# A change to a kernel

A Trainium2 kernel in raw Bass. Each change is traced through the code before it is run; then its result is given, and at the end why.

## The inputs

From the reference program:

~~~python
kernel_name = 'mk_gps_d1_gnn_r16_cf8a9a'
~~~

The reference program's inputs, by name, type and shape:

~~~text
x: float32 [6250, 256]
src: int32 [100000]
dst: int32 [100000]
L0_gnn_W1: float32 [256, 256]
L0_gnn_b1: float32 [256]
L0_gnn_W2: float32 [256, 256]
L0_gnn_b2: float32 [256]
L0_mix_Wq: float32 [256, 256]
L0_mix_Wkv: float32 [512, 256]
L0_mix_Wproj: float32 [256, 256]
L0_mix_bproj: float32 [256]
L0_ffn_Wr: float32 [256, 8]
L0_ffn_br: float32 [8]
L0_ffn_ln_g: float32 [8, 256]
L0_ffn_ln_b: float32 [8, 256]
L0_ffn_W1: float32 [8, 256, 1024]
L0_ffn_b1: float32 [8, 1024]
L0_ffn_W2: float32 [8, 1024, 256]
L0_ffn_b2: float32 [8, 256]
~~~

## The kernel

This version passes the check below. Parts that the changes do not touch are left out, as marked.

~~~python
import concourse.bass as bass
from concourse import mybir
from contextlib import ExitStack
F32 = mybir.dt.float32
F32R = mybir.dt.float32r
I32 = mybir.dt.int32
U16 = mybir.dt.uint16
BF16 = mybir.dt.bfloat16
ALU = mybir.AluOpType
ACT = mybir.ActivationFunctionType
AX = mybir.AxisListType
DVE_ENGINE, PE_ENGINE, SP_ENGINE = mybir.EngineType.DVE, mybir.EngineType.PE, mybir.EngineType.SP
P = 128
N, D, E = 6250, 256, 100000
NT = -(-N // P)
TAIL = N - (NT - 1) * P
ET = -(-E // P)
EPAD = ET * P - E
PAD_DST = 1 << 14
SPI = 17
STEPS = NT * SPI
# ... lines 22 to 24 left out
BLOCKS = NT + STEPS - (ET + NT - 1)
PAIRS = BLOCKS // 2
assert BLOCKS % 2 == 0 and PAIRS % 2 == 0
SG = -(-STEPS // P)
# ... lines 29 to 38 left out
FT = (2 * N + NX * (TS - 1)) // TS
SC = FT * TS // P
DUMP = FT * TS
FAR = 1 << 13
assert N <= FAR
# ... lines 44 to 51 left out
SP_P, SP_W = 125, 800
assert SP_P * SP_W == E
XCH = 7
XIN = NT // XCH
assert NT % XCH == 0
# ... lines 57 to 61 left out
def gps_layer(nc, x, src, dst, wqkv, wproj, bproj, gw1, gb1, gw2, gb2, wr, br, wide, vectors, out):
    whole = ExitStack()
    sems = {}
    def sem(name):
        if name not in sems:
            sems[name] = nc.alloc_semaphore(name=name)
        return sems[name]
# ... lines 69 to 76 left out
    def sb(ctx, name, shape, dt=F32):
        return ctx.enter_context(nc.sbuf_tensor(name, shape, dt))
# ... lines 79 to 82 left out
    def link(eng, s, ins):
        tallies[s] = tallies.get(s, 0) + 1
        ins.then_inc(sem(s), 1)
        eng.wait_ge(sem(s), tallies[s])
    e_dst = dram("edges_dst", [ET * P, 1], I32)
    e_src = dram("edges_src", [ET * P, 1], I32)
# ... lines 89 to 95 left out
    def by_turn(eng, body):
        body(0, 0, True)
        body(1, 1, True)
        with eng.Fori(1, NT // 2) as n:
# ... lines 100 to 102 left out
    with whole, nc.allow_non_contiguous_dma("a few columns of one word"):
        node = sb(whole, "node", [P, BLOCKS, D])
# ... lines 105 to 115 left out
        slot_row = sb(whole, "slot_row", [P, SC], I32)
        slot_sum = sb(whole, "slot_sum", [P, SC], I32)
        slot_pick = sb(whole, "slot_pick", [P, SC, 2])
        which_i = sb(whole, "which_i", [1, FT], I32)
# ... lines 120 to 126 left out
        srcs = sb(steps_ctx, "srcs", [P, ET], I32)
# ... lines 128 to 133 left out
        nmr0 = sb(steps_ctx, "nmr0", [P, NT])
        GP = (STEPS - 1) // 4
        assert GP * 4 >= ET + NT - 1
        pre_ctx = ExitStack()
        first = sb(pre_ctx, "first", [P, SG], I32)
        tile_no = sb(pre_ctx, "tile_no", [P, SG])
        s_no = sb(pre_ctx, "s_no", [P, SG])
        iota_s = sb(pre_ctx, "iota_s", [P, SG * P])
        s_no2 = sb(pre_ctx, "s_no2", [P, 2, 4])
        iota_k = sb(pre_ctx, "iota_k", [P, NT])
        ident_b = sb(pre_ctx, "ident_b", [P, P], BF16)
        ones_b = sb(pre_ctx, "ones_b", [P, 1], BF16)
        def first_of_tiles(eng, edges, name):
            mid = edges[P * P:P * P * (SG - 1)].rearrange("(g p w) -> p g w", p=P, w=P)
            end = (ET - 1) * P
            eng.dma_start(first[1:P, 0:1], edges[P:P * P].rearrange("(p w) -> p w", w=P)[:, 0:1]).then_inc(sem(name), 16)
            eng.dma_start(first[:, 1:SG - 1, None], mid[:, :, 0:1]).then_inc(sem(name), 16)
            eng.dma_start(first[0:ET - 1 - (SG - 1) * P, SG - 1:SG],
# ... lines 152 to 157 stand in the diff
            s_pm = sb(ph, "s_pm", [SP_P, SP_W], I32)
            b_i = sb(ph, "b_i", [SP_P, SP_W + 1], I32)
            b_f = sb(ph, "b_f", [SP_P, SP_W + 1])
            mask = sb(ph, "mask", [SP_P, SP_W])
            scan = sb(ph, "scan", [SP_P, SP_W])
            onesr = sb(ph, "onesr", [SP_P, SP_W])
            rank = sb(ph, "rank", [SP_P, SP_W])
            rank_i = sb(ph, "rank_i", [SP_P, SP_W], I32)
            tri = sb(ph, "tri", [P, P])
            bcur = sb(ph, "bcur", [SP_P, 1])
            base = sb(ph, "base", [SP_P, 1])
            shift = sb(ph, "shift", [SP_P, 1])
            viol = sb(ph, "viol", [SP_P, 1])
            flag = sb(ph, "flag", [1, 1], I32)
            padd = sb(ph, "padd", [1, EPAD], I32)
            pads = sb(ph, "pads", [1, EPAD], I32)
            ps = banks(ph, 2)
            with nc.Block() as block:
                @block.sync
                def _(sp):
                    sp.dma_start(d_pm[:, 0:SP_W], dst.rearrange("(p w) -> p w", w=SP_W)).then_inc(sem("dpm"), 16)
                    sp.wait_ge(sem("edge_mem"), 4)
                    with nc.allow_non_contiguous_dma("one word per row of edges"):
                        sp.dma_start(d_pm[0:SP_P - 1, SP_W:SP_W + 1],
                                     dst.rearrange("(p w) -> p w", w=SP_W)[1:SP_P, 0:1]).then_inc(sem("dpm_next"), 16)
                        first_of_tiles(sp, dst, "first")
                    sp.dma_start(e_dst[0:E, :].rearrange("(a b) o -> a (b o)", a=32),
                                 dst.rearrange("(a b) -> a b", a=32)).then_inc(sem("copy_d"), 16)
                    sp.dma_start(e_dst[E:ET * P, :].rearrange("n o -> o n"), padd[:, :]).then_inc(sem("copy_d"), 16)
# ... lines 187 to 194 stand in the diff
                    pool.memset(ident[:, :], 0.0).then_inc(sem("consts"), 1)
                    pool.memset(onesr[:, :], 1.0).then_inc(sem("consts"), 1)
                    pool.memset(valid[:, :], 1.0).then_inc(sem("consts"), 1)
                    pool.memset(hmask[:, :, :], 1.0).then_inc(sem("consts"), 1)
                    pool.iota(iota_n[:, :], pattern=[[1, P]], base=0, channel_multiplier=0,
                              allow_small_or_imprecise_dtypes=True).then_inc(sem("consts"), 1)
                    pool.iota(tile_no[:, :], pattern=[[P, SG]], base=0, channel_multiplier=1,
                              allow_small_or_imprecise_dtypes=True).then_inc(sem("consts"), 1)
                    pool.wait_ge(sem("consts"), 7)
# ... lines 204 to 207 left out
                    pool.affine_select(out=valid[:, :], in_=valid[:, :], compare_op=ALU.is_gt, fill=0.0, base=N,
# ... lines 209 to 211 left out
                    pool.affine_select(out=tile_no[:, :], in_=tile_no[:, :], compare_op=ALU.is_gt, fill=float(PAD_DST), base=ET,
# ... lines 213 to 217 left out
                    pool.memset(ones_b[:, :], 1.0).then_inc(sem("consts"), 1)
                    pool.iota(iota_s[:, :], pattern=[[1, SG * P]], base=0, channel_multiplier=0,
                              allow_small_or_imprecise_dtypes=True).then_inc(sem("prep_c"), 1)
                    pool.iota(s_no[:, :], pattern=[[P, SG]], base=0, channel_multiplier=1,
                              allow_small_or_imprecise_dtypes=True).then_inc(sem("prep_c"), 1)
                    pool.iota(s_no2[:, :, :], pattern=[[P, 2], [GP, 4]], base=0, channel_multiplier=1,
                              allow_small_or_imprecise_dtypes=True).then_inc(sem("prep_c"), 1)
                    pool.iota(iota_k[:, :], pattern=[[1, NT]], base=0, channel_multiplier=0,
                              allow_small_or_imprecise_dtypes=True).then_inc(sem("prep_c"), 1)
# ... lines 227 to 232 stand in the diff
                        with pool.Fori(0, SP_W) as j:
                            pool.tensor_copy(b_i[:, 0:1], rank_i[:, bass.ds(j, 1)]).then_inc(sem("ord_col"), 1)
                            pool.tensor_copy(b_i[:, 1:2], d_pm[:, bass.ds(j, 1)]).then_inc(sem("ord_col"), 1)
                            pool.tensor_copy(b_i[:, 2:3], s_pm[:, bass.ds(j, 1)]).then_inc(sem("ord_col"), 1)
                            pool.wait_ge(sem("ord_col"), j * 3 + 3)
                            pool.nop(nofuse=True)
                            pool.indirect_dma_start(e_dst, bass.IndirectOffsetOnAxis(ap=b_i[:, 0:1], axis=0),
                                                    b_i[:, 1:2], None).then_inc(sem("ord_dma"), 16)
                            pool.indirect_dma_start(e_src, bass.IndirectOffsetOnAxis(ap=b_i[:, 0:1], axis=0),
# ... lines 242 to 248 left out
                def _(v):
                    v.memset(padd[:, :], PAD_DST).then_inc(sem("edge_mem"), 1)
                    v.memset(pads[:, :], 0).then_inc(sem("edge_mem"), 1)
                    v.memset(d_pm[:, SP_W:SP_W + 1], PAD_DST).then_inc(sem("edge_mem"), 1)
# ... lines 253 to 255 left out
                    v.memset(node[:, NT - 1:BLOCKS, :], 0.0).then_inc(sem("tail0"), 1)
                    v.wait_ge(sem("dpm"), 16)
                    v.wait_ge(sem("dpm_next"), 16)
                    link(v, "ord", v.tensor_scalar(b_i[:, :], d_pm[:, :], 7, None, ALU.arith_shift_right))
                    link(v, "ord", v.tensor_tensor(mask[:, :], b_i[:, 0:SP_W], b_i[:, 1:SP_W + 1], ALU.is_gt))
# ... lines 261 to 265 left out
                    with v.If(unordered > 0):
                        link(v, "ord2", v.tensor_scalar(b_f[:, :], b_i[:, :], float(NT - 1), None, ALU.min))
# ... lines 268 to 272 left out
                        with v.Fori(0, NT) as b:
                            n = b * per + done
                            v.tensor_scalar(mask[:, :], b_f[:, 0:SP_W], bcur[:, :], None, ALU.is_equal).then_inc(sem("ord2"), 1)
# ... lines 276 to 278 left out
                            v.tensor_copy(viol[:, :], scan[:, SP_W - 1:SP_W]).then_inc(sem("ord_tot"), 1)
# ... lines 280 to 290 left out
                def _(t):
                    t.wait_ge(sem("consts"), 15)
                    t.wait_ge(sem("viol"), 1)
                    t.matmul(ps[0][0:1, 0:1], viol[:, :], ones[0:SP_P, 0:1], start=True, stop=True).then_inc(sem("viol_sum"), 1)
                    t.wait_ge(sem("flag"), 1)
                    unordered = t.value_load(flag[0:1, 0:1], min_val=0, max_val=1)
                    with t.If(unordered > 0):
                        with t.Fori(0, NT) as b:
                            t.wait_ge(sem("ord_tot"), b + 1)
                            t.matmul(ps[0][0:SP_P, 0:1], tri[0:SP_P, 0:SP_P], viol[:, :], start=True, stop=True)
                            t.matmul(ps[1][0:SP_P, 0:1], ones[0:SP_P, 0:SP_P], viol[:, :], start=True, stop=True).then_inc(sem("ord_sum"), 1)
        LO, HI = 32, P // 32
        CNT_P = (P, GP - P)
        SCOL = HI * 4
        with ExitStack() as ph:
            ctx_name[0] = "prep"
            tb_i = sb(ph, "tb_i", [P, SG], I32)
            tb = sb(ph, "tb", [P, SG])
            before = sb(ph, "before", [P, SG, SG * P], BF16)
            t_i = sb(ph, "t_i", [P, SG], I32)
# ... lines 311 to 313 left out
            rows_i = sb(ph, "rows_i", [P, 2, SG, P], I32)
            rows_b = sb(ph, "rows_b", [P, SG, P], BF16)
            rows_f = sb(ph, "rows_f", [P, SG, P])
            z_i = sb(ph, "z_i", [P, STEPS - 1], I32)
            hi_i = sb(ph, "hi_i0", [P, STEPS - 1], I32)
            lo_b = sb(ph, "lo_b", [P, STEPS - 1], BF16)
            hi_b = sb(ph, "hi_b", [P, STEPS - 1], BF16)
            hi_hot = sb(ph, "hi_hot", [P, HI, STEPS - 1], BF16)
            lo_flat = acc[:, :].bitcast(BF16)
            lo_hot = lo_flat.rearrange("p (l s) -> p l s", l=LO)
            hi_flat = hi_hot[:, :, :].rearrange("p h s -> p (h s)")
            cnt_s = sb(ph, "cnt_s", [P, SCOL, GP], BF16)
# ... lines 326 to 341 left out
            def count_out(eng, c, lo, hi, op):
                eng.wait_ge(sem("counted"), c + 1)
                op(cnt_s[:, :, lo:hi], ps[:, lo * SCOL:hi * SCOL].rearrange("q (p c) -> q c p", c=SCOL)
                   ).then_inc(sem(f"cnt_{c}"), 1)
            with nc.Block() as block:
                @block.sync
                def _(sp):
                    full = ET // P * P
                    sp.wait_ge(sem("copy_s"), 32)
                    sp.dma_start(rows_i[:, 1, 0:SG - 1, :], e_src_rows[0:full, :].rearrange("(g p) w -> p g w", p=P)
                                 ).then_inc(sem("rows_s"), 16)
                    sp.dma_start(rows_i[0:ET - full, 1, SG - 1, :], e_src_rows[full:ET, :]).then_inc(sem("rows_s"), 16)
                    sp.wait_ge(sem("word_i"), 6)
                    with nc.allow_non_contiguous_dma("small"):
# ... lines 356 to 361 stand in the diff
                    sp.dma_start(w_proj[:, :, :], wproj.rearrange("(c p) n -> p c n", p=P)).then_inc(sem("weights"), 16)
                    for i, (w, b) in enumerate(((gw1, gb1), (gw2, gb2))):
                        sp.dma_start(w_g[i][:, :, :], w.rearrange("(c p) n -> p c n", p=P)).then_inc(sem("weights"), 16)
                        sp.dma_start(b_g[i][:, :], b[None, :].to_broadcast([P, D])).then_inc(sem("weights"), 16)
                    sp.dma_start(b_proj[:, :], bproj[None, :].to_broadcast([P, D])).then_inc(sem("weights"), 16)
                    with nc.allow_non_contiguous_dma("small"):
                        sp.dma_start(w_r[:, :, :], wr.rearrange("(c p) n -> p c n", p=P)).then_inc(sem("weights"), 16)
                        sp.dma_start(b_r[:, :], br[None, :].to_broadcast([P, NX])).then_inc(sem("weights"), 16)
                    sp.wait_ge(sem("words"), 16)
                    sp.wait_ge(sem("weights"), 9 * 16)
                    for c in range(XIN):
                        sp.wait_ge(sem("scaled_v"), (c + 1) * len(SCALE_V))
                        sp.wait_ge(sem("scaled_a"), (c + 1) * len(SCALE_A))
                        sp.dma_start(table[0][c * XCH * P:(c + 1) * XCH * P, :].rearrange("(t p) d -> p t d", p=P),
                                     accv[:, c * XCH:(c + 1) * XCH, :]).then_inc(sem("tab0"), 16)
                    sp.wait_ge(sem("tab0"), XIN * 16)
                @block.gpsimd
                def _(pool):
                    pool.wait_ge(sem("copy_d"), 32)
                    for g in range(SG):
                        pool.wait_ge(sem("t_i"), g + 1)
                        at = bass.IndirectOffsetOnAxis(ap=t_i[:, g:g + 1], axis=0)
                        pool.indirect_dma_start(rows_i[:, 0, g, :], None, e_dst_rows, at).then_inc(sem("rows_d"), 16)
                    pool.wait_ge(sem("counted"), 2)
                    pool.memset(acc[:, NT * D:BLOCKS * D], 0.0).then_inc(sem("acc_tail"), 1)
                @block.vector
                def _(v):
# ... lines 389 to 391 left out
                    link(v, "prp", v.scalar_tensor_tensor(tb[:, :], tb_i[:, :], float(NT - 1), tile_no[:, :], ALU.min, ALU.add))
                    def tiles_before(g):
                        lo = max(g - 1, 0) * P
                        v.tensor_scalar(before[:, g, lo:SG * P], iota_s[:, lo:SG * P], tb[:, g:g + 1], None,
                                        ALU.is_ge).then_inc(sem("before"), 1)
# ... lines 397 to 406 left out
                    for k in range(2):
                        v.tensor_scalar(word_i[:, 0, :, k], t_i[:, :], 1.0, None, ALU.add).then_inc(sem("word_i"), 1)
                        v.tensor_scalar(word_i[:, 1, :, k], b_s[:, :], float(D), None, ALU.mult).then_inc(sem("word_i"), 1)
                        v.tensor_copy(word_i[:, 2, :, k], tb[:, :]).then_inc(sem("word_i"), 1)
                    link(v, "prp", v.tensor_scalar(b_128[:, :], b_s[:, :], float(P), None, ALU.mult))
# ... lines 412 to 415 left out
                    for c, n in enumerate(CNT_P):
                        v.wait_ge(sem("b_s2"), c + 1)
                        v.tensor_tensor(bind[0:n, c, :, :], iota_k[0:n, None, :].to_broadcast([n, 4, NT]),
                                        b_s2[0:n, c, :, None].to_broadcast([n, 4, NT]), ALU.is_equal).then_inc(sem("bind"), 1)
                    def means(lo, hi):
                        for c in range(lo, hi):
                            v.wait_ge(sem(f"x_in{c}"), 16)
                            if c == XIN - 1:
                                v.wait_ge(sem("x_last"), 16)
                            for t in range(c * XCH, (c + 1) * XCH):
                                v.bn_stats(stat[:, t, :], node[:, t, :]).then_inc(sem("stat"), 1)
                    means(0, 2)
                    v.wait_ge(sem("rows_d"), SG * 16)
                    for g in range(SG):
                        v.tensor_scalar(rows_b[:, g, :], rows_i[:, 0, g, :], b_128[:, g:g + 1], float(P),
                                        ALU.subtract, ALU.min).then_inc(sem("rows_b"), 1)
                    for j, (lo, hi) in enumerate(((0, 4 * P), (4 * P, STEPS - 1))):
                        v.wait_ge(sem("rows_t"), j + 1)
                        v.tensor_copy(z_i[:, lo:hi], ps_dst[:, lo:hi]).then_inc(sem("z_i"), 1)
                    v.wait_ge(sem("z_i"), 2)
                    v.tensor_scalar(hi_i[:, :], z_i[:, :], 5, None, ALU.arith_shift_right).then_inc(sem("hi_i"), 1)
# ... lines 437 to 448 stand in the diff
                    v.tensor_tensor(gap[:, :], stat[:, :, 1], stat[:, :, 4], ALU.subtract).then_inc(sem("gap"), 1)
                    v.tensor_tensor(sq[:, :], stat[:, :, 2], stat[:, :, 5], ALU.add).then_inc(sem("sq"), 1)
                    v.wait_ge(sem("gap"), 1)
                    v.scalar_tensor_tensor(gap[:, :], gap[:, :], float(D) / 4.0, gap[:, :], ALU.mult, ALU.mult).then_inc(sem("gap"), 1)
                    v.wait_ge(sem("gap"), 2)
                    v.wait_ge(sem("sq"), 1)
                    link(v, "prp", v.tensor_tensor(sq[:, :], sq[:, :], gap[:, :], ALU.add))
                    v.tensor_scalar(rstd0[:, :], sq[:, :], 1.0 / D, LN_EPS, ALU.mult, ALU.add).then_inc(sem("var"), 1)
                    count_out(v, 0, 0, 64, v.tensor_copy)
# ... lines 458 to 472 left out
                    for c in range(XIN):
                        for k in SCALE_V:
                            i = c * XCH + k
                            v.tensor_scalar(accv[:, i, :], node[:, i, :], by_x[:, i:i + 1], by_1[:, i:i + 1], ALU.mult, ALU.add
                                            ).then_inc(sem("scaled_v"), 1)
                @block.tensor
                def _(t):
                    for s in range(SG):
                        t.wait_ge(sem("before"), s + 1)
# ... lines 482 to 485 left out
                    for c, n in enumerate(CNT_P):
                        for q in range(4):
                            s = q * GP + c * P
# ... lines 489 to 495 left out
                        t.wait_ge(sem("rows_b"), g + 1)
                        ins = t.matmul(ps_dst[:, g * P:(g + 1) * P], rows_b[:, g, :], ident_b[:, :], start=True, stop=True)
                        if g % 4 == 3 or g == SG - 1:
                            ins.then_inc(sem("rows_t"), 1)
                    t.wait_ge(sem("rows_f"), 2)
                    for g in range(SG):
                        n = min(P, ET - g * P)
                        ins = t.transpose(ps_src[:, g * P:g * P + n], rows_f[0:n, g, :], ident[0:n, 0:n])
                        if g % 4 == 3 or g == SG - 1:
# ... lines 505 to 512 stand in the diff
                            ins.then_inc(sem("counted"), 1)
                    t.wait_ge(sem("b_s2"), 2)
                    for c, n in enumerate(CNT_P):
                        t.wait_ge(sem(f"cnt_{c}"), 2)
                        for g in range(4):
                            for h in range(HI):
                                ins = t.matmul(ps_tp[c][0:n, g * P + h * LO:g * P + (h + 1) * LO],
                                               cnt_s[:, h * 4 + g, c * P:c * P + n], ident_b[:, g:P:4], start=True, stop=True)
                        ins.then_inc(sem("cnt_tp"), 1)
                    t.wait_ge(sem("bind"), 2)
                    for c, n in enumerate(CNT_P):
                        t.wait_ge(sem("cnt_t"), c + 1)
                        for g in range(4):
                            ins = t.matmul(ps_deg, cnt_t[0:n, c, g, :], bind[0:n, c, g, :],
                                           start=(c == 0 and g == 0), stop=(c == 1 and g == 3))
# ... lines 528 to 540 stand in the diff
                    a.wait_ge(sem("hi_i"), 1)
                    a.activation(hi_b[:, :], hi_i[:, :], ACT.Copy).then_inc(sem("hi_b"), 1)
                    a.wait_ge(sem("rows_s"), 32)
                    n = ET % P
                    a.activation(rows_f[:, 0:SG - 1, :], rows_i[:, 1, 0:SG - 1, :], ACT.Copy).then_inc(sem("rows_f"), 1)
                    a.activation(rows_f[0:n, SG - 1, :], rows_i[0:n, 1, SG - 1, :], ACT.Copy).then_inc(sem("rows_f"), 1)
                    for j, (lo, hi) in enumerate(((0, 4 * P), (4 * P, ET))):
                        a.wait_ge(sem("rows_t"), j + 3)
                        a.activation(srcs[:, lo:hi], ps_src[:, lo:hi], ACT.Copy).then_inc(sem("srcs"), 1)
# ... lines 550 to 552 left out
                    count_out(a, 1, 160, GP, lambda to, of: a.activation(to, of, ACT.Copy))
                    a.wait_ge(sem("cnt_tp"), 2)
                    a.wait_ge(sem("cnt_t"), 1)
                    a.activation(cnt_t[0:GP - P, 1, :, :].rearrange("p g d -> p (g d)"), ps_tp[1][0:GP - P, :], ACT.Copy
# ... lines 557 to 560 left out
                    for c in range(XIN):
                        for k in SCALE_A:
                            i = c * XCH + k
                            a.activation(accv[:, i, :], node[:, i, :], ACT.Identity, scale=by_x[:, i:i + 1], bias=by_1[:, i:i + 1]
                                         ).then_inc(sem("scaled_a"), 1)
        pre_ctx.close()
# ... lines 567 to 574 left out
        def steps_until_free(n):
            _, regs = nc.values_load_multi_w_load_instructions(
# ... lines 577 to 592 left out
        def four_selects(v, layer, s):
            v.tensor_tensor(sel[:, s % SELS:s % SELS + FOUR, :], iota_n[:, None, :].to_broadcast([P, FOUR, P]),
                            dloc[:, s:s + FOUR, None].to_broadcast([P, FOUR, P]), ALU.is_equal
                            ).then_inc(sem(f"selected{layer}"), 1)
        def blocks_of(s):
            _, regs = nc.values_load_multi_w_load_instructions(
# ... lines 599 to 601 left out
        def tiles_of(s):
            _, regs = nc.values_load_multi_w_load_instructions(
# ... lines 604 to 645 left out
        with ExitStack() as ph:
# ... lines 647 to 657 left out
            with nc.Block() as block:
                @block.sync
                def _(sp):
                    tiles_here(sp, 0)
                @block.gpsimd
                def _(pool):
                    gathers(pool, 0, rows)
                @block.scalar
                def _(a):
                    def one(i, is_first):
                        if not is_first:
                            a.wait_ge(sem("m_xt_ps"), i)
                        a.activation(xc[:, :], tile(node, i), ACT.Identity, scale=rstd0[:, bass.ds(i, 1)],
                                     bias=nmr0[:, bass.ds(i, 1)]).then_inc(sem("m_xc"), 1)
                        a.wait_ge(sem("m_xt_ps"), i + 1)
                        a.activation(xt[:, :, :].rearrange("p c n -> p (c n)"), ps_t[:, 0:KC * P], ACT.Copy
                                     ).then_inc(sem("m_xt"), 1)
                        a.wait_ge(sem("m_qkv"), i + 1)
                        if not is_first:
                            a.wait_ge(sem("m_k"), i)
                        a.activation(eq[:, :], ps_q[:, :], ACT.Exp).then_inc(sem("m_exp"), 1)
                        if not is_first:
                            a.wait_ge(sem("m_kv"), i)
                        a.activation(vv[:, :], ps_v[:, 0:D], ACT.Copy).then_inc(sem("m_v"), 1)
                    for i in range(NT):
                        one(i, i == 0)
                @block.vector
                def _(v):
                    def between(i, k):
                        is_first = i == 0
                        if k == 8:
                            v.wait_ge(sem("m_exp"), i + 1)
                            v.tensor_scalar(eq[:, :], eq[:, :], 1.0, None, ALU.min).then_inc(sem("m_min"), 1)
                            v.wait_ge(sem("m_min"), i + 1)
                            v.wait_ge(sem("m_xt_ps"), i + 1)
                            v.scalar_tensor_tensor(tile(node, i), ps_q[:, 0:D], 0.0, eq[:, 0:D],
                                                   ALU.max, ALU.add).then_inc(sem("m_q"), 1)
                            if not is_first:
                                v.wait_ge(sem("m_kv"), i)
                            v.scalar_tensor_tensor(qk[:, :], ps_q[:, D:2 * D], 0.0, eq[:, D:2 * D],
                                                   ALU.max, ALU.add).then_inc(sem("m_k"), 1)
                    vector_steps(v, 0, between)
                    v.wait_ge(sem("m_closed"), 1)
                    for c in range(KC):
                        v.tensor_tensor(ctx_q[:, c, 0:P].rearrange("p (h d) -> p h d", d=HD),
                                        ps_c[:, c * P:(c + 1) * P].rearrange("p (h d) -> p h d", d=HD),
                                        hmask[:, c, 4 * c:4 * c + 4, None].to_broadcast([P, 4, HD]), ALU.mult
                                        ).then_inc(sem("ctx"), 1)
                        v.tensor_scalar(ks_h[:, c, :], hmask[:, c, :], ps_k[:, c:c + 1], None, ALU.mult
                                        ).then_inc(sem("ctx"), 1)
                @block.tensor
                def _(t):
# ... lines 710 to 712 left out
                    def between(i, k):
# ... lines 714 to 721 left out
                        if k == 3:
# ... lines 723 to 726 left out
                            for lo, n, to in ((0, 2 * D, ps_q), (2 * D, D, ps_v)):
                                for c in range(KC):
                                    ins = t.matmul(to[:, 0:n], xt[:, c, :], w_qkv[:, c, lo:lo + n],
# ... lines 730 to 745 left out
        def slots(eng, body, lag=LAG):
# ... lines 747 to 750 left out
            with eng.Fori(2, PAIRS // 2 - 1) as turn_no:
# ... lines 752 to 755 left out
        def later(eng, name, count, n, d):
            if not isinstance(n, int) or n - d >= 0:
                eng.wait_ge(sem(name), count)
# ... lines 759 to 821 left out
        with ExitStack() as ph:
# ... lines 823 to 827 left out
            with nc.Block() as block:
                @block.sync
                def _(sp):
                    def body(n, q, has):
                        if has(2):
                            sp.wait_ge(sem("c_u0"), n - 1)
                            sp.dma_start(table[1][bass.ds((n - 2) * 2 * P, 2 * P), :].rearrange("(h p) d -> p h d", p=P),
                                         pair(accv, n - 2)).then_inc(sem("tab1"), 16)
                    slots(sp, body)
                    sp.wait_ge(sem("tab1"), PAIRS * 16)
                @block.gpsimd
                def _(pool):
                    def body(n, q, has):
                        if has(2):
                            pool.wait_ge(sem("c_h0"), n - 1)
                            pool.tensor_tensor(pair(accv, n - 2), hh[q][:, :].rearrange("p (h d) -> p h d", h=2),
                                               dis[:, bass.ds((n - 2) * 2, 2), None].to_broadcast([P, 2, D]), ALU.mult
                                               ).then_inc(sem("c_u0"), 1)
                    slots(pool, body)
                @block.tensor
                def _(t):
                    t.wait_ge(sem("ctx"), 2 * KC)
                    for c in range(KC):
                        ins = t.matmul(ps_m[:, c * D:(c + 1) * D], ctx_q[:, c, 0:P], w_proj[:, c, :], start=True, stop=True)
                    ins.then_inc(sem("ctx_w"), 1)
                    conv_tensor(t, 0)
                @block.scalar
                def _(a):
                    a.wait_ge(sem("ctx_w"), 1)
                    a.activation(ctx_q[:, :, :].rearrange("p c o -> p (c o)"), ps_m[:, :], ACT.Copy).then_inc(sem("ctx_s"), 1)
                    conv_scalar(a, 0)
                @block.vector
                def _(v):
                    slots(v, lambda n, q, has: conv_vector(v, 0, n, q, has))
        with ExitStack() as ph:
# ... lines 863 to 877 left out
            with nc.Block() as block:
                @block.sync
                def _(sp):
                    tiles_here(sp, 1)
                @block.gpsimd
                def _(pool):
                    gathers(pool, 1, rows)
                @block.scalar
                def _(a):
                    def loads(i, is_first):
# ... lines 888 to 891 left out
                        else:
                            a.wait_ge(sem("a_xzero"), 1)
                            a.dma_start(xb[0:TAIL, :], x[i * P:N, :]).then_inc(sem("a_x"), 16)
# ... lines 895 to 897 left out
                    def one(i, is_first):
                        if not is_first:
                            a.wait_ge(sem("a_t"), i)
                        a.activation(qc[:, :], tile(node, i), ACT.Copy).then_inc(sem("a_qc"), 1)
# ... lines 902 to 927 left out
                def _(v):
                    def between(i, k):
# ... lines 930 to 933 left out
                        if k == 5:
# ... lines 935 to 941 left out
                            v.tensor_tensor(qd[:, :].rearrange("p (h d) -> p h d", d=HD),
                                            tile(node, i).rearrange("p (h d) -> p h d", d=HD),
# ... lines 944 to 949 left out
                        if k == TURN - 2:
# ... lines 951 to 953 left out
                            v.tensor_tensor(tile(node, i), xb[:, :], b_proj[:, :], ALU.add).then_inc(sem("a_xadd"), 1)
                            v.wait_ge(sem("a_xadd"), i + 1)
                            v.wait_ge(sem("a_mix"), i + 1)
                            v.tensor_tensor(tile(node, i), tile(node, i), mixb[:, :], ALU.add).then_inc(sem("a_node"), 1)
                    vector_steps(v, 1, between)
                @block.tensor
                def _(t):
# ... lines 961 to 993 left out
        with ExitStack() as ph:
# ... lines 995 to 1000 left out
            n_hi = 2 * XCH * SC
            hi_hot = [flat_work[:, q * n_hi:(q + 1) * n_hi].rearrange("p (u s) -> p u s", s=SC) for q in range(2)]
            lo_hot = [sb(ph, f"lo_hot{q}", [P, 2, XCH, P], F32R) for q in range(2)]
            hi_id = [sb(ph, f"hi_id{q}", [P, 2, XCH, SC], F32R) for q in range(2)]
            pos_i, hi_i, lo_i = (sb(ph, n, [P, 2, NT], I32) for n in ("pos_i", "hi_i", "lo_i"))
            hi_c = sb(ph, "hi_c", [P, XIN, 2 * XCH])
            lo_c = sb(ph, "lo_c", [P, XIN, 2 * XCH])
# ... lines 1008 to 1031 left out
            n_i = sb(ph, "n_i", [P, NX], I32)
# ... lines 1033 to 1039 left out
            with nc.Block() as block:
                @block.sync
                def _(sp):
                    for c in range(XIN):
                        n = XCH - (c == XIN - 1)
                        sp.wait_ge(sem("c_u1"), -(-(c + 1) * XCH // 2))
                        sp.dma_start(out[c * XCH * P:(c * XCH + n) * P, :].rearrange("(t p) d -> p t d", p=P),
                                     node[:, c * XCH:c * XCH + n, :]).then_inc(sem("f_sums"), 16)
                    sp.dma_start(out[(NT - 1) * P:N, :], node[0:TAIL, NT - 1, :]).then_inc(sem("f_sums"), 16)
                    sp.wait_ge(sem("c_u1"), PAIRS)
                    sp.dma_start(rows_x[0:1, :], acc[0:1, (BLOCKS - 2) * D:(BLOCKS - 2) * D + DX]).then_inc(sem("f_rows"), 16)
                    sp.wait_ge(sem("f_w"), 3)
                    for c in range(XIN):
                        sp.wait_ge(sem("f_xn2"), (c + 1) * XCH)
                        sp.dma_start(rows_x[1 + c * XCH * P:1 + (c + 1) * XCH * P, :].rearrange("(t p) d -> p t d", p=P),
                                     xnv[:, c * XCH:(c + 1) * XCH, :]).then_inc(sem("f_rows"), 16)
                    sp.wait_ge(sem("f_sums"), (XIN + 1) * 16)
                    sp.wait_ge(sem("f_rows"), (XIN + 1) * 16)
                @block.gpsimd
                def _(pool):
# ... lines 1060 to 1076 left out
                    pool.affine_select(out=dumpp[:, :, :], in_=dumpp[:, :, :], compare_op=ALU.is_ge, fill=0.0, base=-N,
                                       pattern=[[0, 2], [P, NT]], channel_multiplier=1).then_inc(sem("f_c"), 1)
                    def body(n, q, has):
                        if has(2):
# ... lines 1081 to 1083 left out
                            pool.tensor_tensor(xs[q][:, :, :], pair(node, n - 2),
# ... lines 1085 to 1088 left out
                            pool.tensor_tensor(pair(node, n - 2), pair(node, n - 2),
# ... lines 1090 to 1093 left out
                def _(a):
# ... lines 1095 to 1109 left out
                    with a.Fori(0, XIN) as c:
                        for k in range(XCH):
                            i = c * XCH + k
                            a.activation(dense(xnv[:, bass.ds(i, 1), 0:D]), tile(node, i), ACT.Identity, scale=both[:, bass.ds(i, 1)],
                                         bias=nmr[:, bass.ds(i, 1)]).then_inc(sem("f_xn2"), 1)
                    a.wait_ge(sem("f_ids"), 1)
                    for c in range(XIN):
# ... lines 1117 to 1119 left out
                        for k in range(XCH):
                            i = c * XCH + k
                            a.activation(hi_id[c % 2][:, :, k, :],
                                         hi_hot[c % 2][:, k::XCH, :], ACT.Copy, scale=ids[:, i:i + 1]
                                         ).then_inc(sem("f_hid"), 1)
                @block.tensor
                def _(t):
# ... lines 1127 to 1152 left out
                    for c in range(XIN):
                        t.wait_ge(sem("f_lot"), c + 1)
                        t.wait_ge(sem("f_hid"), (c + 1) * XCH)
                        for k in range(XCH):
                            for j in range(2):
                                ins = t.matmul(ps_z[j][:, 0:SC], lo_hot[c % 2][:, j, k, :], hi_id[c % 2][:, j, k, :],
                                               start=(c == 0 and k == 0), stop=(c == XIN - 1 and k == XCH - 1),
# ... lines 1160 to 1162 left out
                def _(v):
# ... lines 1164 to 1180 left out
                    link(v, "f_v", v.scalar_tensor_tensor(gap[:, :], gap[:, :], float(D) / 4.0, gap[:, :], ALU.mult, ALU.mult))
# ... lines 1182 to 1210 left out
                    for j in range(2):
                        link(v, "f_v", v.tensor_reduce(top[:, j, :], ea[:, :, :], AX.X, ALU.max))
                        link(v, "f_v", v.tensor_tensor(eb[:, :, :], ea[:, :, :], b8(top[:, j, :]), ALU.is_equal))
                        link(v, "f_v", v.tensor_tensor(eb[:, :, :], eb[:, :, :], b49(rev[:, :]), ALU.mult))
                        link(v, "f_v", v.tensor_reduce(small[:, :], eb[:, :, :], AX.X, ALU.max))
                        link(v, "f_v", v.tensor_tensor(oh[j][:, :, :], eb[:, :, :], b8(small[:, :]), ALU.is_equal))
# ... lines 1217 to 1234 left out
                    link(v, "f_v", v.tensor_scalar(n_f[:, :], incl[:, :, NT - 1], float(TS - 1), None, ALU.add))
# ... lines 1236 to 1243 left out
                    v.tensor_scalar(which_i[:, :], which[:, :], 1.0, float(-1), ALU.mult, ALU.add).then_inc(sem("f_which"), 1)
# ... lines 1245 to 1256 left out
                    v.tensor_copy(hi_c[:, :, :].rearrange("p c (j t) -> p j c t", j=2),
                                  hi_i[:, :, :].rearrange("p j (c t) -> p j c t", c=XIN)).then_inc(sem("f_hi"), 1)
                    link(v, "f_v", v.tensor_scalar(lo_i[:, :, :], pos_i[:, :, :], P - 1, None, ALU.bitwise_and))
                    link(v, "f_v", v.tensor_copy(lo_c[:, :, :].rearrange("p c (j t) -> p j c t", j=2),
                                                 lo_i[:, :, :].rearrange("p j (c t) -> p j c t", c=XIN)))
                    v.wait_ge(sem("f_hi"), 1)
                    for c in range(XIN):
                        if c >= 2:
                            v.wait_ge(sem("f_hid"), (c - 1) * XCH)
                        v.tensor_tensor(hi_hot[c % 2][:, :, :], places[:, None, 0:SC].to_broadcast([P, 2 * XCH, SC]),
                                        hi_c[:, c, :, None].to_broadcast([P, 2 * XCH, SC]), ALU.is_equal).then_inc(sem("f_hot"), 1)
                        if c >= 2:
                            v.wait_ge(sem("f_inv"), c - 1)
                        v.tensor_tensor(lo_hot[c % 2][:, :, :, :].rearrange("p j t l -> p (j t) l"),
                                        places[:, None, :].to_broadcast([P, 2 * XCH, P]),
                                        lo_c[:, c, :, None].to_broadcast([P, 2 * XCH, P]),
                                        ALU.is_equal).then_inc(sem("f_lot"), 1)
                    v.wait_ge(sem("f_inv"), XIN)
# ... lines 1275 to 1281 left out
                    link(v, "f_v", v.scalar_tensor_tensor(slot_no[:, :], slot_any[:, :], float(MID), slot_no[:, :],
                                                          ALU.mult, ALU.add))
                    v.tensor_copy(slot_row[:, :], slot_no[:, :])
                    link(v, "f_v", v.tensor_scalar(slot_any[:, :], slot_no[:, :], 0.0, float(2 * FAR), ALU.is_equal, ALU.mult))
                    link(v, "f_v", v.scalar_tensor_tensor(slot_sum[:, :], slot_no[:, :], -1.0, slot_any[:, :], ALU.add, ALU.add))
        acc_ctx.close()
        with ExitStack() as ph:
# ... lines 1289 to 1295 left out
            g_row = [sb(ph, f"g_row{i}", [P, 2], I32) for i in range(2)]
            g_sum = [sb(ph, f"g_sum{i}", [P, 2], I32) for i in range(2)]
# ... lines 1298 to 1306 left out
            def pairs(eng, body, peeled=1):
                body(0, 0, True, False)
                body(1, 1, True, False)
                with eng.Fori(1, FT // 2 - peeled) as n:
# ... lines 1311 to 1318 left out
            with nc.Block() as block:
                @block.sync
                def _(sp):
# ... lines 1322 to 1353 left out
                def _(a):
                    def scaled(n, q, is_first):
                        a.wait_ge(sem(f"load_{q}"), (n - q) * 24 + 48)
                        a.wait_ge(sem("e_t"), n + 1)
                        if not (is_first and q == 0):
                            a.wait_ge(sem("e_xs"), n * 2)
                        for c in range(KC):
                            a.activation(xe[:, c, :], ps_x[:, c * TS:(c + 1) * TS], ACT.Identity,
                                         scale=vec[q][:, O_G + c:O_G + c + 1], bias=vec[q][:, O_B + c:O_B + c + 1]
                                         ).then_inc(sem("e_xe"), 1)
                    def one(n, q, is_first, is_last):
                        for m in range(HC):
                            a.wait_ge(sem("e_h"), n * HC + m + 1)
                            if not (is_first and q == 0 and m < 4):
                                a.wait_ge(sem("e_hs"), (n * HC + m - 3) * 2)
                            a.activation(hr[:, m % 4, :], ps_h[m % 4][:, 0:TS], ACT.Gelu,
                                         bias=vec[q][:, O_B1 + m:O_B1 + m + 1]).then_inc(sem("e_g"), 1)
                        if not is_last:
                            scaled(n + 1, 1 - q, is_first and q == 0)
                    scaled(0, 0, True)
                    pairs(a, one)
                @block.vector
                def _(v):
# ... lines 1377 to 1410 left out
                def _(pool):
# ... lines 1412 to 1428 left out
                    def one(n, q, is_first, is_last):
# ... lines 1430 to 1440 left out
                        for h in range(2):
                            pool.indirect_dma_start(out, bass.IndirectOffsetOnAxis(ap=g_sum[q][:, h:h + 1], axis=0),
                                                    ys[q][:, h, :], None, bounds_check=N - 1, oob_is_err=False,
# ... lines 1444 to 1452 left out
                def _(t):
# ... lines 1454 to 1489 left out
def _layout(inputs):
# ... lines 1491 to 1502 left out
    return {
        "x": f["x"], "src": f["src"], "dst": f["dst"],
# ... lines 1505 to 1510 left out
def kernel(**inputs):
# ... lines 1512 to 1518 left out
    out = nc.dram_tensor("out", (N, D), F32, kind="ExternalOutput").ap()
# ... lines 1520 to 1522 left out
~~~

## The check

Each version is built for the chip and then run in the instruction-level simulator with its race detector on. The run must end, and the outputs must be finite and agree with the reference within bounds. A version can fail by a data race, a semaphore race, a deadlock, NaN or inf, wrong values, a read of memory that it has not written, or a refusal by the build. The simulator fills memory that was never written with NaN and refuses most reads of bytes that still belong to an earlier tile.

## Change 1, to the kernel above

~~~diff
--- before.py
+++ after.py
@@ -152,6 +152,10 @@
                           edges[(SG - 1) * P * P:end].rearrange("(p w) -> p w", w=P)[:, 0:1]).then_inc(sem(name), 16)
             eng.dma_start(first[ET - 1 - (SG - 1) * P:ET - (SG - 1) * P, SG - 1:SG],
                           edges[end:end + 1].rearrange("(p w) -> p w", w=1)).then_inc(sem(name), 16)
+        def load_x(eng, c):
+            n = XCH - (c == XIN - 1)
+            eng.dma_start(node[:, c * XCH:c * XCH + n, :],
+                          x[c * XCH * P:(c * XCH + n) * P, :].rearrange("(t p) d -> p t d", p=P)).then_inc(sem(f"x_in{c}"), 16)
         with ExitStack() as ph:
             ctx_name[0] = "order"
             d_pm = sb(ph, "d_pm", [SP_P, SP_W + 1], I32)
@@ -187,8 +191,10 @@
                     sp.dma_start(e_src[0:E, :].rearrange("(a b) o -> a (b o)", a=32),
                                  src.rearrange("(a b) -> a b", a=32)).then_inc(sem("copy_s"), 16)
                     sp.dma_start(e_src[E:ET * P, :].rearrange("n o -> o n"), pads[:, :]).then_inc(sem("copy_s"), 16)
-                    sp.dma_start(s_pm[:, :], src.rearrange("(p w) -> p w", w=SP_W)).then_inc(sem("spm"), 16)
-                    sp.wait_ge(sem("spm"), 16)
+                @block.scalar
+                def _(a):
+                    a.wait_ge(sem("dpm"), 16)
+                    load_x(a, 0)
                 @block.gpsimd
                 def _(pool):
                     pool.memset(ones[:, :], 1.0).then_inc(sem("consts"), 1)
@@ -227,6 +233,7 @@
                     pool.wait_ge(sem("flag"), 1)
                     unordered = pool.value_load(flag[0:1, 0:1], min_val=0, max_val=1)
                     with pool.If(unordered > 0):
+                        pool.dma_start(s_pm[:, :], src.rearrange("(p w) -> p w", w=SP_W)).then_inc(sem("spm"), 16)
                         for s, n in (("copy_d", 32), ("copy_s", 32), ("spm", 16), ("first", 64)):
                             pool.wait_ge(sem(s), n)
                         pool.wait_ge(sem("ranked"), 1)
@@ -356,6 +363,11 @@
                         for k in range(3):
                             sp.dma_start(tab_d[k, :, :].rearrange("(g p) w -> p g w", p=P), word_i[:, k, :, :]
                                          ).then_inc(sem("word_d"), 16)
+                    sp.wait_ge(sem("rows_d"), SG * 16)
+                    for c in range(2, XIN):
+                        load_x(sp, c)
+                    sp.wait_ge(sem("tail0"), 1)
+                    sp.dma_start(node[0:TAIL, NT - 1, :], x[(NT - 1) * P:N, :]).then_inc(sem("x_last"), 16)
                     sp.wait_ge(sem("word_d"), 48)
                     sp.dma_start(words[:, :, :], tab_d).then_inc(sem("words"), 16)
                     sp.dma_start(w_qkv[:, :, :], wqkv.rearrange("(c p) n -> p c n", p=P)).then_inc(sem("weights"), 16)
@@ -437,12 +449,17 @@
                     v.wait_ge(sem("hi_i"), 1)
                     v.scalar_tensor_tensor(lo_b[:, :], hi_i[:, :], -float(LO), z_i[:, :], ALU.mult, ALU.add
                                            ).then_inc(sem("lo_b"), 1)
+                    def by_half(ap, lo):
+                        return ap.rearrange("p (q r) -> p q r", r=GP)[:, :, lo:lo + GP // 2]
                     v.wait_ge(sem("hi_b"), 1)
-                    for h in range(HI):
-                        v.tensor_scalar(hi_hot[:, h, :], hi_b[:, :], float(h), None, ALU.is_equal).then_inc(sem("hots"), 1)
                     v.wait_ge(sem("lo_b"), 1)
-                    for l in range(LO):
-                        v.tensor_scalar(lo_hot[:, l, :], lo_b[:, :], float(l), None, ALU.is_equal).then_inc(sem("hots"), 1)
+                    for lo in (0, GP // 2):
+                        for h in range(HI):
+                            v.tensor_scalar(by_half(hi_hot[:, h, :], lo), by_half(hi_b[:, :], lo), float(h), None, ALU.is_equal
+                                            ).then_inc(sem("hots"), 1)
+                        for l in range(LO):
+                            v.tensor_scalar(by_half(lo_hot[:, l, :], lo), by_half(lo_b[:, :], lo), float(l), None, ALU.is_equal
+                                            ).then_inc(sem("hots"), 1)
                     means(2, XIN)
                     v.wait_ge(sem("stat"), NT)
                     v.tensor_tensor(mean2[:, :], stat[:, :, 1], stat[:, :, 4], ALU.add).then_inc(sem("mean2"), 1)
@@ -505,8 +522,9 @@
                             ins.then_inc(sem("rows_t"), 1)
                     t.wait_ge(sem("dloc"), 2)
                     t.wait_ge(sem("srcs"), 2)
-                    t.wait_ge(sem("hots"), LO + HI)
                     for p in range(GP):
+                        if p % (GP // 2) == 0:
+                            t.wait_ge(sem("hots"), (LO + HI) * (p // (GP // 2) + 1))
                         ins = t.matmul(ps[:, p * SCOL:(p + 1) * SCOL], lo_flat[:, p:LO * (STEPS - 1):GP],
                                        hi_flat[:, p:HI * (STEPS - 1):GP], start=True, stop=True)
                         if p == P - 1 or p == GP - 1:
@@ -528,13 +546,7 @@
                     ins.then_inc(sem("deg"), 1)
                 @block.scalar
                 def _(a):
-                    for c in range(XIN):
-                        n = XCH - (c == XIN - 1)
-                        a.dma_start(node[:, c * XCH:c * XCH + n, :],
-                                    x[c * XCH * P:(c * XCH + n) * P, :].rearrange("(t p) d -> p t d", p=P)
-                                    ).then_inc(sem(f"x_in{c}"), 16)
-                    a.wait_ge(sem("tail0"), 1)
-                    a.dma_start(node[0:TAIL, NT - 1, :], x[(NT - 1) * P:N, :]).then_inc(sem("x_last"), 16)
+                    load_x(a, 1)
                     for j, (lo, hi) in enumerate(ROW_COLS):
                         a.wait_ge(sem("z_i"), j + 1)
                         a.activation(dloc[:, lo:hi], ps_dst[:, lo:hi], ACT.Copy).then_inc(sem("dloc"), 1)
~~~

### Trace

**1. The hunks in diff order.**
- Hunk 1 defines `load_x(eng, c)`: node tiles `c*7 .. c*7+n-1` from x, semaphore `x_in{c}`.
- Hunk 2 removes the SP load of `s_pm` and its `spm` wait, and adds an order-phase scalar stream: wait `dpm`, then `load_x(a, 0)`.
- Hunk 3 issues the `s_pm` load from GpSimd inside the `If`.
- Hunk 4 puts SP loads of chunks 2 to 6 and the tail (`x_last`) after a wait on `rows_d`.
- Hunk 5 writes `hi_hot` and `lo_hot` in two halves; `hots` now totals 72.
- Hunk 6 has TensorE wait for `hots` per half.
- Hunk 7 leaves only `load_x(a, 1)` in the scalar prep stream.

**2. Constants.** N = 6250 gives NT = 49 and TAIL = 106. ET = 782, STEPS = 833, SG = 7, GP = 832 // 4 = 208. BLOCKS = 49 + 833 - 830 = 52. XCH = XIN = 7, LO = 32, HI = 4, SCOL = 16.

**3. Does `load_x` cover x exactly?** c = 0: tiles 0..6, rows 0..895. c = 3: tiles 21..27, rows 2688..3583. c = 6: n = 6, tiles 42..47, rows 5376..6143. The tail adds 106 rows into `node[0:TAIL, 48, :]`. Both sides have shape [128, n, 256]. Chunk 0 comes from the order phase, chunk 1 from scalar, 2..6 from SP. Each `x_in{c}` gets one increment of 16, and `means` waits for 16. Nothing is issued twice.

**4. Chunk 0 in the order phase.** `node` belongs to `whole`, so it outlives the phase. The other printed node writer there is `v.memset(node[:, NT - 1:BLOCKS, :], 0.0)`, tiles 48..51, disjoint from 0..6. The DMA may still be in flight when prep begins, but the first reader is `bn_stats` after `v.wait_ge(sem("x_in0"), 16)`. The wait on `dpm` at 16 is met by a single DMA's full count. Whether a left-out line already defines a scalar stream in this block cannot be seen.

**5. `s_pm` in the If.** Is it written before being read? GpSimd issues the load, then the tuple list waits `("spm", 16)`, and only afterwards does the loop run `pool.tensor_copy(b_i[:, 2:3], s_pm[:, bass.ds(j, 1)])`. One increment of 16 occurs on the taken path. On the other path no printed line reads `s_pm` or waits for `spm`: the removed SP wait went with its DMA. The transfer is int32 to int32, legal from this queue. The If's later waits keep it from outliving the phase.

**6. What else did SP's final wait hold?** The two pad DMAs read `padd` and `pads`, which die with the phase. Can a prep write hit `pads` while `copy_s` is in flight? Roughly, 3 x 3204 + 6 x 3200 + 512 bytes precede `padd`, so `pads` sits near 29.7 KB in the phase; in prep this is near `hi_i`. The printed vector chain to `hi_i` runs through `rows_d`, which is behind `pool.wait_ge(sem("copy_d"), 32)`, but no printed line in that chain names `copy_s`. The removed wait was on `spm`, a different DMA. The Trainium skill's DMA page says completion is not in order between DMAs of an issuing engine, so that wait proved nothing about `copy_s` on the chip. If the detector counts a queue as ordered, however, it did contribute an edge. The left-out lines of the order phase and the behaviour of the block's end decide this; it remains a risk rather than a finding.

**7. SP in prep: can the new waits cycle?** SP waits `word_i` 6, which vector increments before `means(0, 2)`. It then waits `rows_d` at 7 x 16 = 112, coming from GpSimd after `copy_d` and `t_i` 1..7. `t_i` is consumed in printed work ahead of `word_i`, and GpSimd waits for nothing from chunks 2..6. Vector does `means(0, 2)`, needing chunks 0 and 1 only, which come from scalar without any SP step. It then waits `rows_d`, writes the hots, and reaches `means(2, XIN)`. By then SP can issue everything. No cycle arises. The `weights` and `words` loads merely follow later; their counts stay 9 x 16 and 16.

**8. The tail.** `sp.wait_ge(sem("tail0"), 1)` precedes the DMA over the memset tile, so write after write is ordered. Vector waits `x_last` 16 at c = 6. Scalar lost its `tail0` wait together with the DMA that needed it.

**9. Halves of the one-hots.** `by_half` views 832 columns as 4 x 208 and takes [0:104] or [104:208]; output and input are both [128, 4, 104], bf16 in SBUF, legal for `tensor_scalar`. Between the two passes every r in 0..207 is written for each h and l. `lo_hot` fills 32 x 832 x 2 = 53248 bytes, exactly `acc` at 52 x 256 x 4. All inputs are ready: `hi_b` 1 and `lo_b` 1 are both waited for first.

**10. The matmul side.** At p = 0: wait `hots` 36. The operand `lo_flat[:, p:LO * (STEPS - 1):GP]` touches l*832 + q*208 + p, so r = p only. p = 0..103 need only first-half elements, delivered by increments 1..36, all from one in-order vector stream. At p = 104: 104 % 104 = 0, wait 72. p = 207 uses the second half. The `hi_flat` operand has the same residue. The condition is met only at 0 and 104, as 208 is below 208's next multiple.

**11. Overlap of PE reads with second-half writes.** During p < 104 vector writes r = 104..207, interleaved in the same address span but never the same bytes. Would a coarse span test object? The passing code already has vector and scalar filling `cnt_s[:, :, lo:hi]` in interleaved column ranges, which shows element patterns being told apart, as far as printed lines order those.

**12. PSUM.** The first matmuls overwrite `ps` columns. They still follow `dloc` 2 and `srcs` 2, and vector's own `z_i` reads precede `hi_i` and hence `hots` 36. Each matmul writes 16 columns; p = 207 ends at column 3328, and 512-column bank edges are multiples of 16. Vector's concurrent second-half work touches SBUF only, so no bank is shared by it. `counted` is still incremented at p = 127 and p = 207, after all needed hots; `acc` reuse by GpSimd waits for `counted` 2.

**13. Weighing.** Counts, coverage and ordering close at every printed place. The riskiest new access is PE reading half of `lo_hot` while vector writes the rest; it is closed by `t.wait_ge(sem("hots"), (LO + HI) * (p // (GP // 2) + 1))` and the disjoint residues. The remaining doubt is `pads` outliving its phase (a race, if anything), plus a left-out use of `hots` or a scalar stream. The forecast is a pass.

Verdict before the run: it passes the check (chance of passing: 77 in 100).

### Result

The version failed with a data race.

~~~text
RaceCondition: Single-core race (core 0)
WRITE(hi_i0) without proper synchronization with prior op READ(pads) that updates copy_s to 32, but this WRITE only waited on copy_s >= 0. The prior op is SDMA packets on HWDGE queue of SP (qSPDynamicHW) engines 0 (#9 on engine 0).
Prior Instruction I-62 :  SP DMACopy out=[dt.int32@edges_src_set+100000:[[96, 1], [1, 96]]] in=[dt.int32@pads_set:[[96, 1], [1, 96]]] queue=qSPDynamicHW mode=Copy oob_is_err=True cce_op=AluOpType.bypass single_packet=False ant_dge_precooked=True  update:S[copy_s]+=16
Current Instruction I-440 : DVE TensorScalarPtr wait:S[z_i]>=2 out=[dt.int32@hi_i0_set:[[832, 128], [1, 832]]] in=[dt.int32@z_i_set:[[832, 128], [1, 832]], 5] op0=AluOpType.arith_shift_right reverse0=False op1=AluOpType.bypass reverse1=False apply_transpose=False is_tensor_scalar_addr=False is_scalar_tensor_tensor=False is_tensor_tensor_scan=False negate_second_output=False  update:S[hi_i]++1
~~~

## Trying a fix

Step 6 found it: the copy_s DMA reading pads (I-62, to 32) can outlive the order phase, and I-440 writes hi_i0 there knowing copy_s >= 0. Removing SP's spm wait set it off. SP must again hold the block's end until padd and pads are read.

~~~diff
--- before.py
+++ after.py
@@ -192,4 +192,6 @@
                                  src.rearrange("(a b) -> a b", a=32)).then_inc(sem("copy_s"), 16)
                     sp.dma_start(e_src[E:ET * P, :].rearrange("n o -> o n"), pads[:, :]).then_inc(sem("copy_s"), 16)
+                    sp.wait_ge(sem("copy_d"), 32)
+                    sp.wait_ge(sem("copy_s"), 32)
                 @block.scalar
                 def _(a):
~~~

Two increments of 16 reach each of copy_d and copy_s, so both waits at 32 can be met and cover the reads of padd and pads. The block's end most likely carries this to vector, as it did the old spm wait. Neither wait depends on another engine beyond edge_mem, so no cycle appears, and no space is added. The hidden risk is the interleaved halves of lo_hot or a left-out user of hots; a pass is likely. Chance of passing: 86 in 100.

The patched version passed the check.

The pass confirms that waiting for `copy_s` before the block's end removes this race; it was not run on a chip. The patch cures the fault but orders more than needed: the printed `rows_d` chain already waits for `copy_d`, and the bulk edge copies must now also land before SP leaves the phase. "SP must again hold the block's end" is too strong: a vector wait for `copy_s` 32 before the `hi_i` write would serve for this pair, though that was not run. That the block's end carries SP's waits to vector is inferred, since its code is not printed; the pass agrees with it.

## Why change 1 failed

The rule: freed bytes that an SP DMA reads may be rewritten by a compute instruction only after a wait that is ordered after that read, such as a wait for the DMA's own completion or for a later DMA's on the same rings. It comes from the race message; that the increment follows its engine's earlier writes is from the Trainium skill's DMA page.

Before the change, SP ended the phase with `sp.wait_ge(sem("spm"), 16)`. The `s_pm` load has 125 partitions, so k = 5, and its engines include the one that reads `pads`. That the checker credited this order is likely, not shown.

On a chip the failing version's outcome is unclear: `x_in1`, awaited earlier, also ends on that engine, but its order against the SP queue's descriptor is not settled.

The trace in hindsight. Step 6 found the pair and the missing `copy_s` on the chain, then left it as "a risk rather than a finding". It said of the removed wait "so that wait proved nothing about `copy_s` on the chip". That applied the page's warning without counting engines: the warning's example is a later k = 1 behind an earlier k = 16. Here the message places the earlier DMA on engine 0 alone, and the later one, k = 5, includes engine 0. The shape [1, 96] alone does not show the first: the page's rule, applied to its dimension of 96, would give k = 16, and the wait would then have covered only engines 0 to 4. On the path where the `If` is not taken, the deletion removed the only printed order, and step 13 should have ranked it first. Its sentence "Counts, coverage and ordering close at every printed place" was false, since step 6 had left this pair open.

Summing the printed prep tiles would also have pointed to an overlap with `hi_i`, though lines 311 to 313 are left out; the message confirms it.

Step 2 and the counts in steps 3, 7 and 9 hold. Step 7's words "without any SP step" are false: chunk 0 waits for `dpm`, which SP's first DMA raises. No cycle follows, since that DMA waits for nothing. Step 10's "208 is below 208's next multiple" is meaningless; `range(GP)` simply ends at 207. Step 11 argued from `cnt_s` in the passing code; the disjoint residues of step 10 are the reason. The patched version keeps those halves and passed.

To carry over. When a change deletes a DMA and its wait at the end of a phase, list the earlier DMAs on that queue whose engines it covered, and check that for each phase-local tile they read, another wait ordered after the read comes before the next phase reuses its bytes.
